# A change to a kernel

A Trainium2 kernel in raw Bass. Each change is traced through the code before it is run; then its result is given, and at the end why.

## The inputs

From the reference program:

~~~python
kernel_name = 'mk_early_fusion_d1_tok_img768_r4_2d7279'
~~~

The reference program's inputs, by name, type and shape:

~~~text
x: float32 [32, 3, 224, 224]
txt: float32 [32, 77, 192]
L0_tok_W: float32 [192, 768]
L0_tok_b: float32 [192]
L0_ffn_fc1_w: float32 [768, 192]
L0_ffn_fc1_b: float32 [768]
L0_ffn_fc2_w: float32 [192, 768]
L0_ffn_fc2_b: float32 [192]
L0_ffn_gate_pair: float32 [6, 2, 192]
L0_ffn_atom_in_w: float32 [5, 768, 192]
L0_ffn_atom_in_b: float32 [5, 768]
L0_ffn_atom_out_w: float32 [5, 192, 768]
L0_ffn_atom_out_b: float32 [5, 192]
L0_ffn_balance_bias: float32 [6, 2]
~~~

## The kernel

This version passes the check below. Parts that the changes do not touch are left out, as marked.

~~~python
from contextlib import ExitStack
import concourse.bass as bass
import concourse.mybir as mybir
ALU = mybir.AluOpType
ACT = mybir.ActivationFunctionType
AX = mybir.AxisListType
F32 = mybir.dt.float32
F16 = mybir.dt.float16
U32 = mybir.dt.uint32
ABSMAX = bass.bass_isa.ReduceOp.absmax
NB = 32
D = 192
NI = 196
S = 273
PD = 768
KP = PD // 128
HID = 768
KH = HID // 128
NCLS, NATOM = 6, 5
EPS = 1e-5
MB = NI - 128
MC = S - 256
GC = 7
PC = GC * MC
NC = -(-NB // GC)
PCL = (NB - (NC - 1) * GC) * MC
ONE, HI, HI2, LO2, LO1, VW = 1, 2, 194, 258, 322, 450
FLO2, FLO1, FW = 192, 256, 384
SCALE = D ** -0.5
SHIFT = 15 * 0.6931471805599453 - D ** 0.5
MASKED = -30000.0
TOP = 2.0 ** 14
COLS_A, COLS_B = S, S - 128
PCOL_B, PCOL_C, PCOLS = COLS_A, COLS_A + COLS_B, COLS_A + COLS_B + MC
N_STEP = NB * 2 // 4
PAIRS = [(0, 3), (0, 4), (1, 3), (1, 4), (2, 3), (2, 4)]
def atom_tokens(a):
    return (2 * a, 1, 2, 0) if a < 3 else (a - 3, 2, 3, 1)
def valid(n, last):
    return not isinstance(n, int) or 0 <= n < last
def after(n, least):
    return not isinstance(n, int) or n >= least
def build(nc, x, wtok, btok, txtb, txtc, fc1, b1, fc2, b2, gatew, gateb, ain1, ain2, abin,
          aout, about1, about2, out_ab, out_c, out_cls):
    split_c = nc.dram_tensor("split_c", [NC * PC, VW], F16).ap()
    attn_c = nc.dram_tensor("attn_c", [NC * PC, D], F32).ap()
    ctx = ExitStack()
    with ctx:
        def sb(name, shape, dt, within=ctx):
            return within.enter_context(nc.sbuf_tensor(name, shape, dt))
        def sem(name):
            return ctx.enter_context(nc.semaphore(name))
        bank = [ctx.enter_context(nc.psum_tensor(f"bank{b}", [128, 512], F32)) for b in range(8)]
# ... lines 54 to 56 left out
        ident = sb("ident", [128, 128], F16)
        ident32 = sb("ident32", [128, 128], F32)
        w1hi = sb("w1hi", [128, 2, HID], F16)
        w1lo = sb("w1lo", [128, 2, HID], F16)
        w2hi = sb("w2hi", [128, KH, D], F16)
        w2lo = sb("w2lo", [128, KH, D], F16)
        b1_sb = sb("b1_sb", [128, KH], F32)
        peak = sb("peak", [128, 3], F32)
# ... lines 65 to 71 left out
        x2 = sb("x2", [128, 2, 4, D], F32)
        v2 = sb("v2", [128, 2, 4, FW], F16)
        xt2 = sb("xt2", [128, 2, 3, 512], F16)
        st2 = sb("st2", [128, 4, 6], F32)
        mv2 = sb("mv2", [128, 4, 2], F32)
# ... lines 77 to 82 left out
        btok_sb = sb("btok_sb", [128, D], F32, actx)
        never = sb("never", [128, 128], F16, actx)
        v = sb("v", [128, 4, 2, VW], F16, actx)
        vcall = sb("vcall", [MC, NB, VW], F16, actx)
        vc = sb("vc", [MC, 2, VW], F16, actx)
        xt = sb("xt", [128, 2, 4, S + 1], F16, actx)
        ct = sb("ct", [128, 4, NC * PC], F16, actx)
        x32 = sb("x32", [128, 2, 2, D], F32, actx)
        p32 = sb("p32", [128, 2, PCOLS], F32, actx)
        phi = sb("phi", [128, 2, PCOLS], F16, actx)
        plo = sb("plo", [128, 2, PCOLS], F16, actx)
        xc32 = sb("xc32", [PC, NC, D], F32, actx)
        vcp = sb("vcp", [PC, NC, VW], F16, actx)
        ac = sb("ac", [MC, 2, D], F32, actx)
        st = sb("st", [128, 2, 6], F32, actx)
        mv = sb("mv", [128, 2, 2], F32, actx)
        ve = sb("ve", [128, 2], F32, actx)
        rstd = sb("rstd", [128, 2], F32, actx)
        stc = sb("stc", [PC, NC, 6], F32, actx)
        mvc = sb("mvc", [PC, NC, 2], F32, actx)
        vec = sb("vec", [PC, NC], F32, actx)
        rstdc = sb("rstdc", [PC, NC], F32, actx)
        rden = sb("rden", [128, 3], F32, actx)
        w1st = sb("w1st", [128, 2, HID], F32, actx)
# ... lines 107 to 109 left out
        g32 = sb("g32", [128, 3, 512], F32, bctx)
        ghi = sb("ghi", [128, 2, KH, 512], F16, bctx)
        glo = sb("glo", [128, 2, KH, 512], F16, bctx)
        acp = sb("acp", [PC, NC, D], F32, bctx)
        ain1_sb = sb("ain1_sb", [128, NATOM, HID], F32, bctx)
        ain2_sb = sb("ain2_sb", [64, NATOM, HID], F32, bctx)
# ... lines 116 to 118 left out
        about2_sb = sb("about2_sb", [64, NATOM], F32, bctx)
        hcls = sb("hcls", [96, 2, D], F32, bctx)
        xcls = sb("xcls", [96, 2, D], F32, bctx)
        gw_sb = sb("gw_sb", [96, 2, 2, D], F32, bctx)
        gb_sb = sb("gb_sb", [96, 2, 2], F32, bctx)
        scr = sb("scr", [96, D], F32, bctx)
        dots = sb("dots", [96, 2, 5], F32, bctx)
        sq = sb("sq", [96, 2, 3], F32, bctx)
        rn = sb("rn", [96, 2, 3], F32, bctx)
        lg = sb("lg", [96, 2, 8], F32, bctx)
        stk = sb("stk", [96, 2, 6], F32, bctx)
        mvk = sb("mvk", [96, 2, 2], F32, bctx)
        xct1 = sb("xct1", [128, NCLS, NB], F32, bctx)
        xct2 = sb("xct2", [64, NCLS, NB], F32, bctx)
        gt = sb("gt", [128, KH, 2, NCLS, NB], F32, bctx)
        cand1 = sb("cand1", [128, 2, NCLS, NB], F32, bctx)
        cand2 = sb("cand2", [64, 2, NCLS, NB], F32, bctx)
        ps_tok = [bank[0], bank[1]]
        ps_t = bank[2][:, :].bitcast(F16).rearrange("p (a k n) -> p a k n", a=2, k=4)
        ps_s = bank[3]
        ps_o, ps_oc = bank[4], bank[5]
        ps_t2 = [bank[b][:, :].bitcast(F16)[:, 0:768].rearrange("p (a k n) -> p a k n", a=2, k=3) for b in (2, 0)]
        ps_f1 = [bank[1], bank[6], bank[7]]
        ps_f2 = [bank[4], bank[5]]
        ps_ct = bank[3]
        ld_w = sem("ld_w")
        ld_x = [sem(f"ld_x{b}") for b in range(4)]
        ld_txtc = sem("ld_txtc")
        ld_txtb = [sem(f"ld_txtb{b}") for b in range(4)]
        ld_ffn = sem("ld_ffn")
        ld_split = sem("ld_split")
        st_split = sem("st_split")
        st_ac = [sem(f"st_ac{b}") for b in range(2)]
        ld_acp = sem("ld_acp")
        ld_atom = sem("ld_atom")
        ld_hcls = sem("ld_hcls")
        st_out = sem("st_out")
# ... lines 156 to 164 left out
        c_turned = sem("c_turned")
        c_kept = sem("c_kept")
        w_peak = sem("w_peak")
        w_peaks = sem("w_peaks")
# ... lines 169 to 171 left out
        tokb_done = sem("tokb_done")
        ha_ready = sem("ha_ready")
        hb_ready = sem("hb_ready")
        stat_done = sem("stat_done")
        mv_ready = sem("mv_ready")
# ... lines 177 to 180 left out
        vlo_ready = sem("vlo_ready")
        t_done = sem("t_done")
        xt_ready = sem("xt_ready")
        xtc_ready = sem("xtc_ready")
        vc_ready = sem("vc_ready")
        qk_done = sem("qk_done")
        p_exp = sem("p_exp")
        p_lo = sem("p_lo")
# ... lines 189 to 223 left out
        k_out = sem("k_out")
        def slots(eng, slot, between=None):
            for i in range(-2, 2):
                slot(0, i)
                if between and i == 0:
                    between()
            with eng.Fori(0, (NB - 4) // 4) as t:
                for c in range(2, 6):
                    slot(t, c)
            for i in range(NB - 2, NB):
                slot(0, i)
        last_step = N_STEP + 2
        def steps(eng, step, between=None):
            for s in range(-2, 2):
                step(0, s)
                if between and s == 1:
                    between()
            with eng.Fori(0, (N_STEP - 4) // 2) as t:
                for c in range(2, 4):
                    step(t, c)
            for s in range(N_STEP - 2, last_step + 1):
                step(0, s)
        def tiles(s):
            if isinstance(s, int) and s >= N_STEP:
                return (4, PC) if s == N_STEP else (1, PCL)
            return 4, 128
        def rows(s, k):
            if isinstance(s, int) and s >= N_STEP:
                return hc[0:tiles(s)[1], 4 * (s - N_STEP) + k, :]
            return h[:, s * 4 + k, :]
        def rows_all(s):
            n, m = tiles(s)
            if isinstance(s, int) and s >= N_STEP:
                return hc[0:m, 4 * (s - N_STEP):4 * (s - N_STEP) + n, :]
            return h[:, bass.ds(s * 4, 4), :]
        def tiles_before(s):
            return s * 4 if not isinstance(s, int) or s <= N_STEP + 1 else 4 * (N_STEP + 1) + 1
        def pairs_before(s):
            return s * 2 if not isinstance(s, int) or s <= N_STEP + 1 else 2 * (N_STEP + 1) + 1
        block = ctx.enter_context(nc.Block())
        @block.sync
        def _(eng):
# ... lines 266 to 272 left out
            eng.wait_ge(c_split, 2)
            eng.dma_start(split_c.rearrange("(c p) d -> p c d", p=PC), vcp[:, :, :]).then_inc(st_split, 16)
            eng.dma_start(x_sb[:, 2], x[2]).then_inc(ld_x[2], 16)
            eng.dma_start(x_sb[:, 3], x[3]).then_inc(ld_x[3], 16)
# ... lines 277 to 282 left out
            eng.dma_start(b2_sb[:, :], b2).then_inc(ld_ffn, 16)
            def slot(t, c):
                i = t * 4 + c
                if valid(i, NB) and valid(i + 6, NB) or isinstance(i, int) and -2 <= i < 0:
                    eng.wait_ge(tokb_done, i + 3)
                    eng.dma_start(x_sb[:, (c + 2) % 4], x[i + 6]).then_inc(ld_x[(c + 2) % 4], 16)
                if valid(i, NB):
                    eng.wait_ge(attn_added, 3 * (i + 1))
                    eng.dma_start(attn_c[bass.ds(i * MC, MC), :], ac[:, c % 2, :]).then_inc(st_ac[c % 2], 16)
                    if valid(i + 4, NB):
                        eng.dma_start(hs[MB:128, c % 4, 1, :], txtb[i + 4]).then_inc(ld_txtb[c % 4], 16)
            for i in range(-2, 2):
                slot(0, i)
            with eng.Fori(0, 6) as t:
                for c in range(2, 6):
                    slot(t, c)
            for i in range(26, NB):
                slot(0, i)
            for b in range(2):
                eng.wait_ge(st_ac[b], 16 * NB // 2)
            eng.dma_start(acp[:, 0:NC - 1, :],
                          attn_c[0:(NC - 1) * PC, :].rearrange("(c p) d -> p c d", p=PC)).then_inc(ld_acp, 16)
            eng.dma_start(acp[0:PCL, NC - 1, :], attn_c[(NC - 1) * PC:NB * MC, :]).then_inc(ld_acp, 16)
            for n in range(NCLS):
                eng.dma_start(hcls[32 * (n % 3):32 * (n % 3) + 32, n // 3, :],
                              h[n:n + 1, 0:2 * NB:2, :]).then_inc(ld_hcls, 16)
            eng.dma_start(gw_sb[:, :, :, :], gatew).then_inc(ld_hcls, 16)
            eng.dma_start(gb_sb[:, :, :], gateb).then_inc(ld_hcls, 16)
            for dst, src in ((ain1_sb[:, :, :], ain1), (ain2_sb[:, :, :], ain2), (abin_sb[:, :, :], abin),
                             (aout_sb[:, :, :, :], aout), (about1_sb[:, :], about1), (about2_sb[:, :], about2)):
                eng.dma_start(dst, src).then_inc(ld_atom, 16)
            def step(t, c):
                s = t * 2 + c
                if valid(s - 1, last_step):
                    n, m = tiles(s - 1)
                    eng.wait_ge(y_ready, tiles_before(s - 1) + n)
                    if isinstance(s, int) and s - 1 >= N_STEP:
                        g = 4 * (s - 1 - N_STEP)
                        dst = out_c[0:m, g:g + n, :]
                    else:
                        dst = out_ab[s - 1]
                    eng.dma_start(dst, rows_all(s - 1)).then_inc(st_out, 16)
            def class_out():
                eng.wait_ge(k_out, 4)
                eng.dma_start(out_cls, hcls[:, :, :]).then_inc(st_out, 16)
# ... lines 328 to 330 left out
        def _(eng):
            def tokens(t, c, half):
                n, b, m = t * 4 + c, c % 4, (128, MB)[half]
                if not valid(n, NB):
                    return
                if half == 0:
                    if isinstance(n, int) and n == 0:
                        eng.wait_ge(ld_w, 32)
                    eng.wait_ge(ld_x[b], (t + (c // 4 + 1)) * 16)
                if after(n, 1):
                    eng.wait_ge((ha_ready, hb_ready)[half], n)
                for k in range(KP):
                    mm = eng.matmul(ps_tok[half][0:m, 0:D], x_sb[:, b, k, 128 * half:128 * half + m],
                                    wtok_sb[:, k, :], start=(k == 0), stop=(k == KP - 1))
                mm.then_inc((toka_done, tokb_done)[half], 1)
            def turn(t, c):
                n, b = t * 4 + c, c % 4
                if not valid(n, NB):
                    return
                eng.wait_ge(vhi_ready, 2 * (n + 1))
                eng.wait_ge(vlo_ready, 2 * (n + 1))
                if after(n, 1):
                    eng.wait_ge(xt_ready, n)
                for a in range(2):
                    for k, src in enumerate(split_columns(v[:, b, a, :])):
                        mm = eng.transpose(ps_t[:, a, k, :], src, ident[:, :])
                mm.then_inc(t_done, 1)
            def split_columns(r):
                return r[:, HI:HI + 128], r[:, LO1:LO1 + 128], r[:, HI2:HI2 + 128], r[:, HI + 128:HI2 + 64]
            def product(out, b, t0, t1, s0, s1):
                X = xt[:, b]
                eng.matmul(out, X[:, 0, t0:t1], X[:, 0, s0:s1], start=True, stop=False)
                eng.matmul(out, X[:, 0, t0:t1], X[:, 1, s0:s1], start=False, stop=False)
                eng.matmul(out, X[:, 1, t0:t1], X[:, 0, s0:s1], start=False, stop=False)
                eng.matmul(out, X[:, 3, t0:t1], X[:, 2, s0:s1], start=False, stop=False)
                eng.matmul(out, X[64:128, 2, t0:t1], X[64:128, 3, s0:s1], start=False, stop=False)
            def scores(t, c):
                n, b = t * 4 + c, c % 2
                if not valid(n, NB):
                    return
                eng.wait_ge(xt_ready, n + 1)
                eng.wait_ge(xtc_ready, n + 1)
                if isinstance(n, int) and n == 0:
                    eng.wait_ge(masks_ready, 3)
                if after(n, 1):
                    eng.wait_ge(p_exp, 4 * n)
                for t0, t1, col, width in ((0, 128, 0, COLS_A), (128, 256, PCOL_B, COLS_B), (256, S, PCOL_C, MC)):
                    m = t1 - t0
                    product(ps_s[0:m, col:col + width], b, t0, t1, t0, S)
                    mm = eng.matmul(ps_s[0:m, col:col + m], ident[0:m, 0:m], never[0:m, 0:m],
                                    start=False, stop=True)
                mm.then_inc(qk_done, 1)
            def values(t, c):
                n, b, pb = t * 4 + c, c % 4, c % 2
                if not valid(n, NB):
                    return
                eng.wait_ge(p_exp, 4 * (n + 1))
                eng.wait_ge(p_lo, 2 * (n + 1))
                eng.wait_ge(vc_ready, n + 1)
                if after(n, 1):
                    eng.wait_ge(attn_added, 3 * n)
                blocks = ((128, 0), (128, PCOL_B - 128), (MC, PCOL_C - 256))
                for q, (s0, s1, out) in enumerate(((0, 128, ps_o[:, 0:D + 1]), (128, 256, ps_o[:, D + 1:2 * D + 2]),
                                                   (256, S, ps_oc[0:MC, 0:D + 1]))):
                    for r in range(q + 1):
                        m, col = blocks[r]
                        row = vc[:, pb, :] if r == 2 else v[:, b, r, :]
                        hi, lo = phi[0:m, pb, col + s0:col + s1], plo[0:m, pb, col + s0:col + s1]
                        eng.matmul(out, hi, row[:, ONE:HI2], start=(r == 0), stop=False)
                        eng.matmul(out, lo, row[:, ONE:HI2], start=False, stop=False)
                        eng.matmul(out[:, 129:D + 1], hi, row[:, LO2:LO1], start=False, stop=False)
                        mm = eng.matmul(out[:, 1:129], hi, row[:, LO1:VW], start=False, stop=(r == q))
                mm.then_inc(pv_done, 1)
            def turn_c():
                eng.wait_ge(masks_ready, 3)
                eng.wait_ge(c_split, 2)
                for g in range(NC):
                    if g:
                        eng.wait_ge(c_kept, g)
                    for k, src in enumerate(split_columns(vcp[:, g, :])):
                        mm = eng.transpose(ps_t[:, 0, k, 0:PC], src, ident[0:PC, 0:PC])
                    mm.then_inc(c_turned, 1)
                eng.wait_ge(c_kept, NC)
            def slot(t, c):
                tokens(t, c + 2, 0)
                turn(t, c + 1)
                if isinstance(t, int) and c == -2:
                    turn_c()
                tokens(t, c + 2, 1)
                scores(t, c + 1)
                values(t, c)
            slots(eng, slot)
            def turn2(t, c):
                s, b = t * 2 + c, c % 2
                if not valid(s, last_step):
                    return
                n, m = tiles(s)
                eng.wait_ge(v2hi_ready, s + 1)
                eng.wait_ge(v2lo_ready, 2 * (s + 1))
                if isinstance(s, int) and s == 0:
                    eng.wait_ge(attn_added, 3 * NB)
                if after(s, 1):
                    eng.wait_ge(xt2_ready, pairs_before(s))
                for k in range(n):
                    for j, src in enumerate((v2[0:m, b, k, 0:128], v2[0:m, b, k, FLO1:FW], v2[0:m, b, k, 128:FLO1])):
                        mm = eng.transpose(ps_t2[k // 2][:, k % 2, j, 0:m], src, ident[0:m, 0:m])
                    if k % 2 or k == n - 1:
                        mm.then_inc(t2_done, 1)
            def fc1_products(t, c):
                s, b = t * 2 + c, c % 2
                if not valid(s, last_step):
                    return
                n, m = tiles(s)
                N = n * m
# ... lines 445 to 447 left out
                X = xt2[:, b]
                for q in range(KH):
                    if after(s, 1) or q >= 3:
                        eng.wait_ge(gelu_done, s * KH + (q - 2))
                    out = ps_f1[q % 3][:, 0:N]
# ... lines 453 to 459 left out
            def fc2_products(t, c):
                s, b = t * 2 + c, c % 2
                if not valid(s, last_step):
                    return
                n, m = tiles(s)
                eng.wait_ge(ghi_ready, KH * (s + 1))
                eng.wait_ge(glo_ready, KH * (s + 1))
                if after(s, 1):
                    eng.wait_ge(y_ready, tiles_before(s))
                for k in range(n):
                    out = ps_f2[k // 2][0:m, D * (k % 2):D * (k % 2) + D]
                    for q in range(KH):
                        hi, lo = ghi[:, b, q, m * k:m * k + m], glo[:, b, q, m * k:m * k + m]
                        eng.matmul(out, hi, w2hi[:, q, :], start=(q == 0), stop=False)
                        eng.matmul(out, hi, w2lo[:, q, :], start=False, stop=False)
                        mm = eng.matmul(out, lo, w2hi[:, q, :], start=False, stop=(q == KH - 1))
                    if k % 2 or k == n - 1:
                        mm.then_inc(f2_done, 1)
            def step(t, c):
                turn2(t, c + 1)
                fc1_products(t, c)
                fc2_products(t, c - 1)
            def class_tokens():
                eng.wait_ge(k_xcls, 2)
                for j in range(2):
                    w = slice(96 * j, 96 * j + 96)
                    eng.transpose(ps_ct[:, w], xcls[:, j, 0:128], ident32[0:96, 0:96])
                    mm = eng.transpose(ps_ct[0:64, 192 + 96 * j:288 + 96 * j], xcls[:, j, 128:D],
                                       ident32[0:96, 0:96])
                mm.then_inc(k_turned, 1)
                eng.wait_ge(k_xct, 2)
                eng.wait_ge(ld_atom, 16 * 6)
                eng.wait_ge(gelu_done, 2 * KH)
                for a in range(NATOM):
                    n0, dn, n, _ = atom_tokens(a)
                    for q in range(KH):
# ... lines 496 to 500 left out
                        eng.matmul(out, ain1_sb[:, a, w], xct1[:, n0:n0 + dn * (n - 1) + 1:dn, :],
                                   start=True, stop=False)
                        mm = eng.matmul(out, ain2_sb[:, a, w], xct2[:, n0:n0 + dn * (n - 1) + 1:dn, :],
                                        start=False, stop=True)
                        if q % 3 == 2:
                            mm.then_inc(k_hid, 1)
                eng.wait_ge(k_gelu, NATOM * KH)
                for a in range(NATOM):
                    n0, dn, n, r = atom_tokens(a)
                    for half, (m, out) in enumerate(((128, ps_f1[0]), (64, ps_f1[1]))):
                        out = out[0:m, 0:384].rearrange("p (r n b) -> p r n b", r=2, n=NCLS)
                        for q in range(KH):
                            mm = eng.matmul(out[:, 1 - r, n0:n0 + dn * (n - 1) + 1:dn, :],
                                            aout_sb[:, a, q, 128 * half:128 * half + m],
                                            gt[:, q, 1 - r, n0:n0 + dn * (n - 1) + 1:dn, :],
                                            start=(q == 0), stop=(q == KH - 1))
                        mm.then_inc(k_cand, 1)
                eng.wait_ge(k_biased, 2 * NATOM)
                for j in range(2):
                    for r in range(2):
                        out = (ps_f1[2], ps_ct)[j][0:96, D * r:D * r + D]
                        eng.transpose(out[:, 0:128], cand1[:, r, 3 * j:3 * j + 3, :], ident32[:, :])
                        mm = eng.transpose(out[:, 128:D], cand2[:, r, 3 * j:3 * j + 3, :], ident32[0:64, 0:64])
                    mm.then_inc(k_back, 1)
                eng.wait_ge(k_out, 4)
            steps(eng, step, class_tokens)
        @block.scalar
        def _(eng):
            eng.wait_ge(c_norm, NC)
            eng.copy(vcp[:, :, HI:HI2], xc32[:, :, :]).then_inc(c_hi, 1)
            eng.copy(vcp[:, :, HI2:LO2], xc32[:, :, 128:D]).then_inc(c_hi, 1)
            def slot(t, c):
                n, b = t * 4 + (c + 1), (c + 1) % 2
                if valid(n, NB):
                    eng.wait_ge(qk_done, n + 1)
                    if after(n, 2):
                        eng.wait_ge(p_lo, 2 * (n - 1))
                        eng.wait_ge(pv_done, n - 1)
                    for dst in (p32, phi):
                        for m, c0, c1 in ((128, 0, PCOL_C), (MC, PCOL_C, PCOLS)):
                            eng.activation(dst[0:m, b, c0:c1], ps_s[0:m, c0:c1], ACT.Exp, bias=shift[0:m, 0:1],
                                           scale=SCALE).then_inc(p_exp, 1)
                n, b = t * 4 + (c + 2), (c + 2) % 4
                if valid(n, NB):
                    eng.wait_ge(x32_ready, 2 * (n + 1))
                    if after(n, 4):
                        eng.wait_ge(pv_done, n - 3)
                    eng.copy(v[:, b, :, HI:HI2], x32[:, c % 2, :, :]).then_inc(vhi_ready, 1)
                    eng.copy(v[:, b, :, HI2:LO2], x32[:, c % 2, :, 128:D]).then_inc(vhi_ready, 1)
            slots(eng, slot)
            def gelu(t, c, q):
                s = t * 2 + c
                N = tiles(s)[0] * tiles(s)[1]
                eng.wait_ge(f1_done, s * KH + (q + 1))
                if after(s, 1) or q >= 3:
                    eng.wait_ge(glo_ready, s * KH + (q - 2))
                eng.activation(g32[:, q % 3, 0:N], ps_f1[q % 3][:, 0:N], ACT.Gelu, bias=b1_sb[:, q:q + 1],
                               scale=down[:, 0:1]).then_inc(gelu_done, 1)
            def gelu_hi(t, c, q):
                s = t * 2 + c
                N = tiles(s)[0] * tiles(s)[1]
                eng.wait_ge(gelu_done, s * KH + (q + 1))
                if q == 0 and after(s, 2):
                    eng.wait_ge(f2_done, pairs_before(s - 1))
                eng.activation(ghi[:, c % 2, q, 0:N], g32[:, q % 3, 0:N], ACT.Copy,
                               scale=up[:, 3:4]).then_inc(ghi_ready, 1)
            def step(t, c):
                s = t * 2 + c
# ... lines 569 to 575 left out
                if valid(n, last_step):
                    k, m = tiles(n)
                    eng.wait_ge(x2_ready, tiles_before(n) + k)
                    if after(n, 2):
                        eng.wait_ge(t2_done, pairs_before(n - 1))
                    eng.copy(v2[0:m, c % 2, 0:k, 0:D], x2[0:m, c % 2, 0:k, :]).then_inc(v2hi_ready, 1)
            def class_tokens():
                eng.wait_ge(ld_atom, 16 * 6)
                for a in range(NATOM):
                    n0, dn, n, r = atom_tokens(a)
                    for q in range(KH):
                        eng.wait_ge(k_hid, 2 * a + q // 3 + 1)
                        src = ps_f1[(2 * a + q // 3) % 3][:, 96 * (q % 3):96 * (q % 3) + NB * n]
                        eng.activation(gt[:, q, r, n0:n0 + dn * (n - 1) + 1:dn, :],
                                       src.rearrange("p (n b) -> p n b", b=NB), ACT.Gelu,
                                       bias=abin_sb[:, a, q:q + 1]).then_inc(k_gelu, 1)
                eng.wait_ge(k_abs, 2)
                eng.activation(lg[:, :, 3], lg[:, :, 2], ACT.Tanh, scale=0.5).then_inc(k_tanh, 1)
                for a in range(NATOM):
                    n0, dn, n, r = atom_tokens(a)
                    for half, (m, src, dst, bias) in enumerate(((128, ps_f1[0], cand1, about1_sb),
                                                                (64, ps_f1[1], cand2, about2_sb))):
                        eng.wait_ge(k_cand, 2 * NATOM)
                        src = src[0:m, 0:384].rearrange("p (r n b) -> p r n b", r=2, n=NCLS)
                        eng.activation(dst[:, 1 - r, n0:n0 + dn * (n - 1) + 1:dn, :],
                                       src[:, 1 - r, n0:n0 + dn * (n - 1) + 1:dn, :], ACT.Identity,
                                       bias=bias[:, a:a + 1]).then_inc(k_biased, 1)
            steps(eng, step, class_tokens)
        @block.gpsimd
        def _(eng):
            eng.memset(half_neg[:, :], -0.5).then_inc(const_ready, 1)
            eng.memset(eps[:, :], EPS).then_inc(const_ready, 1)
            eng.memset(shift[:, :], SHIFT).then_inc(const_ready, 1)
            eng.memset(ident[:, :], 0.0).then_inc(const_ready, 1)
            eng.memset(ident32[:, :], 0.0).then_inc(const_ready, 1)
            eng.memset(never[:, :], 0.0).then_inc(const_ready, 1)
# ... lines 612 to 615 left out
            eng.wait_ge(const_ready, 10)
            eng.affine_select(out=ident[:, :], in_=ident[:, :], compare_op=ALU.not_equal, fill=1.0,
                              base=0, pattern=[[-1, 128]], channel_multiplier=1).then_inc(masks_ready, 1)
            eng.affine_select(out=ident32[:, :], in_=ident32[:, :], compare_op=ALU.not_equal, fill=1.0,
# ... lines 620 to 622 left out
            eng.wait_ge(c_mv, NC)
            eng.tensor_tensor(vec[:, :], mvc[:, :, 1], eps[0:PC, 0:NC], ALU.add).then_inc(c_ve, 1)
            eng.wait_ge(c_ve, 1)
            eng.tensor_tensor(rstdc[:, :], vec[:, :], half_neg[0:PC, 0:NC], ALU.pow).then_inc(c_rstd, 1)
            eng.wait_ge(c_hi, 2)
            eng.tensor_tensor(vcp[:, :, LO1:VW], xc32[:, :, 0:128], vcp[:, :, HI:HI + 128],
                              ALU.subtract).then_inc(c_split, 1)
            eng.tensor_tensor(vcp[:, :, LO2:LO1], xc32[:, :, 128:D], vcp[:, :, HI2:LO2],
                              ALU.subtract).then_inc(c_split, 1)
            def slot(t, c):
                n, b = t * 4 + (c + 1), (c + 1) % 2
                if valid(n, NB):
                    if isinstance(n, int) and n == 0:
                        eng.wait_ge(c_kept, NC)
                        eng.wait_ge(ld_split, 16)
                    if after(n, 2):
                        eng.wait_ge(qk_done, n - 1)
                    eng.tensor_copy(xt[:, b, :, 256:S], ct[:, :, bass.ds(n * MC, MC)]).then_inc(xtc_ready, 1)
                    if after(n, 2):
                        eng.wait_ge(pv_done, n - 1)
                    eng.tensor_copy(vc[:, b, :], vcall[:, n, :]).then_inc(vc_ready, 1)
                n, b = t * 4 + (c + 2), (c + 2) % 4
                if valid(n, NB):
                    eng.wait_ge(mv_ready, 2 * (n + 1))
                    eng.tensor_tensor(ve[:, :], mv[:, :, 1], eps[:, 0:2], ALU.add).then_inc(ve_ready, 1)
                    eng.wait_ge(ve_ready, n + 1)
                    eng.tensor_tensor(rstd[:, :], ve[:, :], half_neg[:, 0:2], ALU.pow).then_inc(rstd_ready, 1)
                    eng.wait_ge(vhi_ready, 2 * (n + 1))
                    eng.tensor_tensor(v[:, b, :, LO1:VW], x32[:, c % 2, :, 0:128], v[:, b, :, HI:HI + 128],
                                      ALU.subtract).then_inc(vlo_ready, 1)
                    eng.tensor_tensor(v[:, b, :, LO2:LO1], x32[:, c % 2, :, 128:D], v[:, b, :, HI2:LO2],
                                      ALU.subtract).then_inc(vlo_ready, 1)
            def weight_peaks():
                eng.wait_ge(w_peak, 3)
                eng.partition_all_reduce(peaks[:, 0:3], peak[:, :], 128, ABSMAX).then_inc(w_peaks, 1)
            slots(eng, slot, weight_peaks)
            def step(t, c):
                n, b = t * 2 + (c + 2), c % 2
                if not valid(n, last_step):
                    return
                k, m = tiles(n)
# ... lines 664 to 677 left out
            def class_rows():
                eng.wait_ge(k_dve, 4)
                eng.tensor_tensor(lg[:, :, 0], mvk[:, :, 1], eps[0:96, 0:2], ALU.add).then_inc(k_ve, 1)
                eng.wait_ge(k_ve, 1)
                eng.tensor_tensor(lg[:, :, 1], lg[:, :, 0], half_neg[0:96, 0:2], ALU.pow).then_inc(k_rstd, 1)
                eng.wait_ge(k_gates, 1)
                eng.tensor_tensor(rn[:, :, :], sq[:, :, :],
                                  half_neg[0:96, 0:6].rearrange("p (a b) -> p a b", a=2), ALU.pow).then_inc(k_rn, 1)
            steps(eng, step, class_rows)
        @block.vector
        def _(eng):
            eng.wait_ge(ld_txtc, 16)
            for g in range(NC):
                eng.bn_stats(stc[:, g, :], hc[:, g, :]).then_inc(c_stat, 1)
            for g in range(NC):
                eng.wait_ge(c_stat, g + 1)
                eng.bn_aggr(mvc[:, g, :], stc[:, g, :]).then_inc(c_mv, 1)
            eng.wait_ge(c_rstd, 1)
            for g in range(NC):
                eng.tensor_scalar(xc32[:, g, :], hc[:, g, :], mvc[:, g, 0:1], rstdc[:, g:g + 1],
                                  ALU.subtract, ALU.mult).then_inc(c_norm, 1)
            def keep_c():
                for g in range(NC):
                    eng.wait_ge(c_turned, g + 1)
                    eng.tensor_copy(ct[:, :, PC * g:PC * g + PC], ps_t[:, 0, :, 0:PC]).then_inc(c_kept, 1)
            def low_probs(t, c):
                n, b = t * 4 + c, c % 2
                if not valid(n, NB):
                    return
                eng.wait_ge(p_exp, 4 * (n + 1))
                if after(n, 2):
                    eng.wait_ge(pv_done, n - 1)
                for m, c0, c1 in ((128, 0, PCOL_C), (MC, PCOL_C, PCOLS)):
                    eng.tensor_tensor(plo[0:m, b, c0:c1], p32[0:m, b, c0:c1], phi[0:m, b, c0:c1],
                                      ALU.subtract).then_inc(p_lo, 1)
            def add_bias(t, c, half):
                n, b, m = t * 4 + c, c % 4, (128, MB)[half]
                if not valid(n, NB):
                    return
                done, ready = ((toka_done, ha_ready), (tokb_done, hb_ready))[half]
                eng.wait_ge(done, n + 1)
                eng.tensor_tensor(hs[0:m, b, half, :], ps_tok[half][0:m, 0:D], btok_sb[0:m, :],
                                  ALU.add).then_inc(ready, 1)
                if half:
                    eng.wait_ge(ld_txtb[b], (t + (c // 4 + 1)) * 16)
                eng.wait_ge(ready, n + 1)
                eng.bn_stats(st[:, half, :], hs[:, b, half, :]).then_inc(stat_done, 1)
            def aggregate(t, c, half):
                if valid(t * 4 + c, NB):
                    eng.bn_aggr(mv[:, half, :], st[:, half, :]).then_inc(mv_ready, 1)
            def statistics_there(t, c, half):
                n = t * 4 + c
                if valid(n, NB):
                    eng.wait_ge(stat_done, n * 2 + (half + 1))
            def keep_columns(t, c):
                n, b = t * 4 + c, c % 2
                if not valid(n, NB):
                    return
                eng.wait_ge(t_done, n + 1)
                if after(n, 2):
                    eng.wait_ge(qk_done, n - 1)
                eng.tensor_copy(xt[:, b, :, 0:256].rearrange("p k (a n) -> p a k n", a=2),
                                ps_t[:, :, :, :]).then_inc(xt_ready, 1)
            def normalise(t, c):
                n, b = t * 4 + c, c % 2
                if not valid(n, NB):
                    return
                eng.wait_ge(mv_ready, 2 * (n + 1))
                eng.wait_ge(rstd_ready, n + 1)
                if after(n, 2):
                    eng.wait_ge(vlo_ready, 2 * (n - 1))
                for a in range(2):
                    eng.tensor_scalar(x32[:, b, a, :], hs[:, c % 4, a, :], mv[:, a, 0:1], rstd[:, a:a + 1],
                                      ALU.subtract, ALU.mult).then_inc(x32_ready, 1)
            def add_attention(t, c):
                n, b = t * 4 + c, c % 2
                if not valid(n, NB):
                    return
                eng.wait_ge(pv_done, n + 1)
                eng.reciprocal(rden[:, 0:2], ps_o[:, 0:D + 2:D + 1]).then_inc(rden_ready, 1)
                eng.reciprocal(rden[0:MC, 2:3], ps_oc[0:MC, 0:1]).then_inc(rden_ready, 1)
                eng.wait_ge(rden_ready, 2 * (n + 1))
                for a in range(2):
                    eng.scalar_tensor_tensor(h[:, n * 2 + a, :], ps_o[:, (D + 1) * a + 1:(D + 1) * (a + 1)],
                                             rden[:, a:a + 1], hs[:, c % 4, a, :],
                                             ALU.mult, ALU.add).then_inc(attn_added, 1)
                if after(n, 2):
                    eng.wait_ge(st_ac[b], (t * 2 + c // 2) * 16)
                eng.tensor_scalar(ac[:, b, :], ps_oc[0:MC, 1:D + 1], rden[0:MC, 2:3], None,
                                  ALU.mult).then_inc(attn_added, 1)
            def slot(t, c):
                add_bias(t, c + 2, 0)
                if isinstance(t, int) and c == -2:
                    keep_c()
                statistics_there(t, c + 2, 0)
                keep_columns(t, c + 1)
                aggregate(t, c + 2, 0)
                add_bias(t, c + 2, 1)
                statistics_there(t, c + 2, 1)
                low_probs(t, c)
                aggregate(t, c + 2, 1)
                normalise(t, c + 2)
                add_attention(t, c)
            def split_weights():
                eng.wait_ge(ld_ffn, 64)
                eng.tensor_reduce(peak[:, 0:1], w1st[:, :, :], AX.XY, ALU.max, apply_absolute_value=True).then_inc(w_peak, 1)
                eng.tensor_reduce(peak[:, 1:2], b1_sb[:, :], AX.X, ALU.max, apply_absolute_value=True).then_inc(w_peak, 1)
                eng.tensor_reduce(peak[:, 2:3], w2st[:, :, :], AX.XY, ALU.max, apply_absolute_value=True).then_inc(w_peak, 1)
                eng.wait_ge(w_peaks, 1)
                eng.scalar_tensor_tensor(peaks[:, 3:4], peaks[:, 0:1], float(D), peaks[:, 1:2],
                                         ALU.mult, ALU.add).then_inc(w_pow, 1)
                eng.wait_ge(w_pow, 1)
                eng.tensor_scalar(peaks[:, :], peaks[:, :], 2.0 ** -60, None, ALU.max).then_inc(w_pow, 1)
                eng.wait_ge(w_pow, 2)
                eng.tensor_scalar(pow2[:, :].bitcast(U32), peaks[:, :].bitcast(U32), 0x7F800000, None,
                                  ALU.bitwise_and).then_inc(w_pow, 1)
                eng.wait_ge(w_pow, 3)
                eng.tensor_scalar(down[:, :], pow2[:, :], 1 / TOP, None, ALU.mult).then_inc(w_pow, 1)
                eng.wait_ge(w_pow, 4)
                eng.reciprocal(up[:, :], down[:, :]).then_inc(w_pow, 1)
                eng.wait_ge(w_pow, 5)
                eng.tensor_tensor(down[:, 1:2], down[:, 2:3], down[:, 3:4], ALU.mult).then_inc(w_pow, 1)
                eng.wait_ge(w_pow, 6)
                for src, hi, lo, k in ((w1st, w1hi, w1lo, 0), (w2st, w2hi, w2lo, 2)):
                    eng.tensor_scalar(hi[:, :, :], src[:, :, :], up[:, k:k + 1], None, ALU.mult).then_inc(w_split, 1)
                for n, (src, hi, lo, k) in enumerate(((w1st, w1hi, w1lo, 0), (w2st, w2hi, w2lo, 2))):
                    eng.wait_ge(w_split, n + 1)
                    eng.scalar_tensor_tensor(lo[:, :, :], src[:, :, :], up[:, k:k + 1], hi[:, :, :],
                                             ALU.mult, ALU.subtract).then_inc(w_split, 1)
            slots(eng, slot, split_weights)
            eng.wait_ge(attn_added, 3 * NB)
            def statistics(t, c):
                s = t * 2 + c
                if not valid(s, last_step):
                    return
                n, m = tiles(s)
# ... lines 814 to 823 left out
            def aggregate2(t, c):
                s = t * 2 + c
                if not valid(s, last_step):
                    return
                n, m = tiles(s)
                for k in range(n):
                    eng.bn_aggr(mv2[0:m, k, :], st2[0:m, k, :]).then_inc(mv2_ready, 1)
            def normalise2(t, c):
                s, b = t * 2 + c, c % 2
                if not valid(s, last_step):
                    return
                n, m = tiles(s)
                eng.wait_ge(mv2_ready, tiles_before(s) + n)
                eng.wait_ge(rstd2_ready, s + 1)
                if after(s, 2):
                    eng.wait_ge(v2lo_ready, 2 * (s - 1))
                for k in range(n):
                    eng.tensor_scalar(x2[0:m, b, k, :], rows(s, k), mv2[0:m, k, 0:1], rstd2[0:m, k:k + 1],
                                      ALU.subtract, ALU.mult).then_inc(x2_ready, 1)
            def keep_columns2(t, c):
                s, b = t * 2 + c, c % 2
                if not valid(s, last_step):
                    return
                n, m = tiles(s)
                if after(s, 2):
                    eng.wait_ge(f1_done, (s - 1) * KH)
                for j in range((n + 1) // 2):
                    w = min(2, n - 2 * j)
                    eng.wait_ge(t2_done, pairs_before(s) + (j + 1))
                    eng.tensor_copy(xt2[:, b, :, 2 * m * j:2 * m * j + w * m].rearrange("p k (a n) -> p a k n", a=w),
                                    ps_t2[j][:, 0:w, :, 0:m]).then_inc(xt2_ready, 1)
            def low_gelu(t, c, q):
                s = t * 2 + c
                if not valid(s, last_step):
                    return
                N = tiles(s)[0] * tiles(s)[1]
                eng.wait_ge(ghi_ready, s * KH + (q + 1))
                if q == 0 and after(s, 2):
                    eng.wait_ge(f2_done, pairs_before(s - 1))
                eng.scalar_tensor_tensor(glo[:, c % 2, q, 0:N], g32[:, q % 3, 0:N], up[:, 3:4],
                                         ghi[:, c % 2, q, 0:N], ALU.mult, ALU.subtract).then_inc(glo_ready, 1)
            def outputs(t, c):
                s = t * 2 + c
                if not valid(s, last_step):
                    return
                n, m = tiles(s)
                eng.wait_ge(h2b_ready, s + 1)
                for k in range(n):
                    if k % 2 == 0:
                        eng.wait_ge(f2_done, pairs_before(s) + (k // 2 + 1))
                    eng.scalar_tensor_tensor(rows(s, k), ps_f2[k // 2][0:m, D * (k % 2):D * (k % 2) + D],
                                             down[0:m, 1:2], rows(s, k), ALU.mult, ALU.add).then_inc(y_ready, 1)
            def step(t, c):
                statistics(t, c + 2)
                keep_columns2(t, c + 1)
                aggregate2(t, c + 2)
                for q in range(3):
                    low_gelu(t, c, q)
                normalise2(t, c + 2)
                for q in range(3, KH):
                    low_gelu(t, c, q)
                outputs(t, c - 1)
# ... lines 886 to 914 left out
                def linked(ins):
                    link[0] += 1
                    ins.then_inc(k_dve, 1)
                    eng.wait_ge(k_dve, link[0])
# ... lines 919 to 939 left out
_OUT_AB = (N_STEP, 128, 4, D)
_OUT_C = (PC, NC, D)
_OUT_CLS = (96, 2, D)
def kernel(**inputs):
# ... lines 944 to 956 left out
    def per_class(w):
        w = w.reshape(2, 3, 1, *w.shape[1:]).swapaxes(0, 1)
        w = np.broadcast_to(w, (3, 2, NB) + w.shape[3:])
        return w.swapaxes(1, 2).reshape(96, 2, *w.shape[3:])
# ... lines 961 to 981 left out
    for name, val in laid.items():
        val = np.ascontiguousarray(val)
        arrays[f"in_{name}"] = val
        args.append(nc.dram_tensor(f"in_{name}", val.shape, mb.dt.from_np(val.dtype), kind="ExternalInput").ap())
    for name, shape in (("ab", _OUT_AB), ("c", _OUT_C), ("cls", _OUT_CLS)):
        args.append(nc.dram_tensor(f"out_{name}", shape, F32, kind="ExternalOutput").ap())
# ... lines 988 to 996 left out
~~~

## The check

Each version is built for the chip and then run in the instruction-level simulator with its race detector on. The run must end, and the outputs must be finite and agree with the reference within bounds. A version can fail by a data race, a semaphore race, a deadlock, NaN or inf, wrong values, a read of memory that it has not written, or a refusal by the build. The simulator fills memory that was never written with NaN and refuses most reads of bytes that still belong to an earlier tile.

## Change 1, to the kernel above

~~~diff
--- before.py
+++ after.py
@@ -134,7 +134,7 @@
         cand1 = sb("cand1", [128, 2, NCLS, NB], F32, bctx)
         cand2 = sb("cand2", [64, 2, NCLS, NB], F32, bctx)
         ps_tok = [bank[0], bank[1]]
-        ps_t = bank[2][:, :].bitcast(F16).rearrange("p (a k n) -> p a k n", a=2, k=4)
+        ps_t = [bank[b][:, :].bitcast(F16)[:, 0:512].rearrange("p (k n) -> p k n", k=4) for b in (2, 6, 7)]
         ps_s = bank[3]
         ps_o, ps_oc = bank[4], bank[5]
         ps_t2 = [bank[b][:, :].bitcast(F16)[:, 0:768].rearrange("p (a k n) -> p a k n", a=2, k=3) for b in (2, 0)]
@@ -350,10 +350,10 @@
                 eng.wait_ge(vhi_ready, 2 * (n + 1))
                 eng.wait_ge(vlo_ready, 2 * (n + 1))
                 if after(n, 1):
-                    eng.wait_ge(xt_ready, n)
+                    eng.wait_ge(xt_ready, 2 * n)
                 for a in range(2):
                     for k, src in enumerate(split_columns(v[:, b, a, :])):
-                        mm = eng.transpose(ps_t[:, a, k, :], src, ident[:, :])
+                        mm = eng.transpose(ps_t[a][:, k, :], src, ident[:, :])
                 mm.then_inc(t_done, 1)
             def split_columns(r):
                 return r[:, HI:HI + 128], r[:, LO1:LO1 + 128], r[:, HI2:HI2 + 128], r[:, HI + 128:HI2 + 64]
@@ -368,7 +368,7 @@
                 n, b = t * 4 + c, c % 2
                 if not valid(n, NB):
                     return
-                eng.wait_ge(xt_ready, n + 1)
+                eng.wait_ge(xt_ready, 2 * (n + 1))
                 eng.wait_ge(xtc_ready, n + 1)
                 if isinstance(n, int) and n == 0:
                     eng.wait_ge(masks_ready, 3)
@@ -408,17 +408,17 @@
                     if g:
                         eng.wait_ge(c_kept, g)
                     for k, src in enumerate(split_columns(vcp[:, g, :])):
-                        mm = eng.transpose(ps_t[:, 0, k, 0:PC], src, ident[0:PC, 0:PC])
+                        mm = eng.transpose(ps_t[0][:, k, 0:PC], src, ident[0:PC, 0:PC])
                     mm.then_inc(c_turned, 1)
                 eng.wait_ge(c_kept, NC)
             def slot(t, c):
                 tokens(t, c + 2, 0)
+                tokens(t, c + 2, 1)
                 turn(t, c + 1)
                 if isinstance(t, int) and c == -2:
                     turn_c()
-                tokens(t, c + 2, 1)
+                values(t, c)
                 scores(t, c + 1)
-                values(t, c)
             slots(eng, slot)
             def turn2(t, c):
                 s, b = t * 2 + c, c % 2
@@ -529,8 +529,16 @@
             eng.wait_ge(c_norm, NC)
             eng.copy(vcp[:, :, HI:HI2], xc32[:, :, :]).then_inc(c_hi, 1)
             eng.copy(vcp[:, :, HI2:LO2], xc32[:, :, 128:D]).then_inc(c_hi, 1)
-            def slot(t, c):
-                n, b = t * 4 + (c + 1), (c + 1) % 2
+            def keep_columns_b(t, c):
+                n, b = t * 4 + c, c % 2
+                if not valid(n, NB):
+                    return
+                eng.wait_ge(t_done, n + 1)
+                if after(n, 2):
+                    eng.wait_ge(qk_done, n - 1)
+                eng.copy(xt[:, b, :, 128:256], ps_t[1][:, :, :]).then_inc(xt_ready, 1)
+            def exponents(t, c):
+                n, b = t * 4 + c, c % 2
                 if valid(n, NB):
                     eng.wait_ge(qk_done, n + 1)
                     if after(n, 2):
@@ -540,13 +548,18 @@
                         for m, c0, c1 in ((128, 0, PCOL_C), (MC, PCOL_C, PCOLS)):
                             eng.activation(dst[0:m, b, c0:c1], ps_s[0:m, c0:c1], ACT.Exp, bias=shift[0:m, 0:1],
                                            scale=SCALE).then_inc(p_exp, 1)
-                n, b = t * 4 + (c + 2), (c + 2) % 4
+            def high_parts(t, c):
+                n, b = t * 4 + c, c % 4
                 if valid(n, NB):
                     eng.wait_ge(x32_ready, 2 * (n + 1))
                     if after(n, 4):
                         eng.wait_ge(pv_done, n - 3)
                     eng.copy(v[:, b, :, HI:HI2], x32[:, c % 2, :, :]).then_inc(vhi_ready, 1)
                     eng.copy(v[:, b, :, HI2:LO2], x32[:, c % 2, :, 128:D]).then_inc(vhi_ready, 1)
+            def slot(t, c):
+                keep_columns_b(t, c + 1)
+                high_parts(t, c + 2)
+                exponents(t, c + 1)
             slots(eng, slot)
             def gelu(t, c, q):
                 s = t * 2 + c
@@ -699,7 +712,7 @@
             def keep_c():
                 for g in range(NC):
                     eng.wait_ge(c_turned, g + 1)
-                    eng.tensor_copy(ct[:, :, PC * g:PC * g + PC], ps_t[:, 0, :, 0:PC]).then_inc(c_kept, 1)
+                    eng.tensor_copy(ct[:, :, PC * g:PC * g + PC], ps_t[0][:, :, 0:PC]).then_inc(c_kept, 1)
             def low_probs(t, c):
                 n, b = t * 4 + c, c % 2
                 if not valid(n, NB):
@@ -718,9 +731,13 @@
                 eng.wait_ge(done, n + 1)
                 eng.tensor_tensor(hs[0:m, b, half, :], ps_tok[half][0:m, 0:D], btok_sb[0:m, :],
                                   ALU.add).then_inc(ready, 1)
+            def statistics1(t, c, half):
+                n, b = t * 4 + c, c % 4
+                if not valid(n, NB):
+                    return
                 if half:
                     eng.wait_ge(ld_txtb[b], (t + (c // 4 + 1)) * 16)
-                eng.wait_ge(ready, n + 1)
+                eng.wait_ge((ha_ready, hb_ready)[half], n + 1)
                 eng.bn_stats(st[:, half, :], hs[:, b, half, :]).then_inc(stat_done, 1)
             def aggregate(t, c, half):
                 if valid(t * 4 + c, NB):
@@ -736,8 +753,7 @@
                 eng.wait_ge(t_done, n + 1)
                 if after(n, 2):
                     eng.wait_ge(qk_done, n - 1)
-                eng.tensor_copy(xt[:, b, :, 0:256].rearrange("p k (a n) -> p a k n", a=2),
-                                ps_t[:, :, :, :]).then_inc(xt_ready, 1)
+                eng.tensor_copy(xt[:, b, :, 0:128], ps_t[0][:, :, :]).then_inc(xt_ready, 1)
             def normalise(t, c):
                 n, b = t * 4 + c, c % 2
                 if not valid(n, NB):
@@ -749,13 +765,17 @@
                 for a in range(2):
                     eng.tensor_scalar(x32[:, b, a, :], hs[:, c % 4, a, :], mv[:, a, 0:1], rstd[:, a:a + 1],
                                       ALU.subtract, ALU.mult).then_inc(x32_ready, 1)
-            def add_attention(t, c):
-                n, b = t * 4 + c, c % 2
+            def denominators(t, c):
+                n = t * 4 + c
                 if not valid(n, NB):
                     return
                 eng.wait_ge(pv_done, n + 1)
                 eng.reciprocal(rden[:, 0:2], ps_o[:, 0:D + 2:D + 1]).then_inc(rden_ready, 1)
                 eng.reciprocal(rden[0:MC, 2:3], ps_oc[0:MC, 0:1]).then_inc(rden_ready, 1)
+            def add_attention(t, c):
+                n, b = t * 4 + c, c % 2
+                if not valid(n, NB):
+                    return
                 eng.wait_ge(rden_ready, 2 * (n + 1))
                 for a in range(2):
                     eng.scalar_tensor_tensor(h[:, n * 2 + a, :], ps_o[:, (D + 1) * a + 1:(D + 1) * (a + 1)],
@@ -766,16 +786,19 @@
                 eng.tensor_scalar(ac[:, b, :], ps_oc[0:MC, 1:D + 1], rden[0:MC, 2:3], None,
                                   ALU.mult).then_inc(attn_added, 1)
             def slot(t, c):
+                low_probs(t, c)
                 add_bias(t, c + 2, 0)
+                statistics1(t, c + 2, 0)
+                statistics_there(t, c + 2, 0)
+                add_bias(t, c + 2, 1)
+                aggregate(t, c + 2, 0)
+                statistics1(t, c + 2, 1)
                 if isinstance(t, int) and c == -2:
                     keep_c()
-                statistics_there(t, c + 2, 0)
+                statistics_there(t, c + 2, 1)
                 keep_columns(t, c + 1)
-                aggregate(t, c + 2, 0)
-                add_bias(t, c + 2, 1)
-                statistics_there(t, c + 2, 1)
-                low_probs(t, c)
                 aggregate(t, c + 2, 1)
+                denominators(t, c)
                 normalise(t, c + 2)
                 add_attention(t, c)
             def split_weights():
~~~

### Trace

1. The hunks, in order.
- `ps_t` becomes three fp16 views [128, 4, 128] on banks 2, 6 and 7.
- PE `turn`: waits `xt_ready >= 2n`; half `a` goes to `ps_t[a]` (banks 2 and 6).
- PE `scores`: waits `xt_ready >= 2(n+1)`.
- PE `turn_c` writes `ps_t[0]`. The PE slot order becomes tokens 0, tokens 1, turn, values, scores.
- ScalarE: the new `keep_columns_b` copies `ps_t[1]` to `xt[:, b, :, 128:256]` and increments `xt_ready`. The order is keep_columns_b(c+1), high_parts(c+2), exponents(c+1).
- VectorE `keep_c` reads `ps_t[0]`.
- `add_bias` is split, and `statistics1` takes the `bn_stats`.
- `keep_columns` copies only `xt[:, b, :, 0:128]`.
- `denominators` is split from `add_attention`, and the VectorE slot is reordered.

2. Shapes and operands. A bank as fp16 has 1024 columns, and `[:, 0:512]` with k=4 gives [128, 4, 128]. The targets `xt[:, b, :, 0:128]` and `xt[:, b, :, 128:256]` have the same shape, and half a=1 still lands in columns 128..255. ScalarE may read PSUM at element-aligned addresses. Its SBUF target starts at fp16 element offsets, which is aligned. `turn` writes all four k of `ps_t[1]` before `t_done`, so the copy reads written bytes. The operands are legal.

3. Can the two readers collide in a bank? The Trainium skill, page "PSUM — Partial Sum Buffer", states that two engines on one bank and quadrant at once raise an error, reads against reads included. VectorE reads bank 2 and ScalarE reads bank 6, so they are apart. Bank 6 is next written as `ps_f1[1]`. Part of `fc1_products` is left out. The PE queue reaches it only after `scores(31)` waited for `xt_ready >= 64`, which includes the last ScalarE copy.

4. Is `xt_ready` ambiguous with two producers? Both copies of image n wait for `t_done >= n+1`. `turn(n+1)` waits for `xt_ready >= 2(n+1)` before it produces `t_done = n+2`.
- n=0: the count 2 can only be the VectorE and ScalarE copies of image 0, since image 1's copies need `t_done >= 2`.
- n=15: 32 is reached by the copies of images 0..15 and no others.
- n=31: the final value is 64.
All waits are at even values, and each is met by one fixed set of increments. That wait also keeps `turn(n+1)` off banks 2 and 6 until both reads are complete.

5. Overwrite of `xt[:, b]` by ScalarE. `scores(n-2)` reads the same slot. `eng.wait_ge(qk_done, n - 1)` in `keep_columns_b` means images 0..n-2 are scored, and the increment sits on the last matmul. The three writers use columns 0:128, 128:256 and 256:273, which are disjoint.

6. Deadlock, slot -2.
- PE: tokens(0,0), tokens(0,1), `turn_c`.
- VectorE: add_bias and statistics for image 0 need only `toka_done`, `tokb_done` and `ld_txtb[0]`. Then `keep_c` answers `c_turned`, then aggregate(0,1) runs.
- GpSimd: slot -2 skips n=-1 and gives `rstd` after `mv_ready >= 2`.
- VectorE normalise(0), ScalarE high_parts(0) and GpSimd `vlo_ready = 2` follow.
Every wait in this slot is met.

7. Slot -1. tokens(1,·) need `ha_ready` and `hb_ready >= 1`, both from slot -2. `turn(0)` needs `vhi_ready` and `vlo_ready >= 2`, also given there. Both copies then run. `scores(0)` needs `xt_ready >= 2` and `xtc_ready >= 1`. GpSimd gives the latter first in its slot, after `c_kept` and `ld_split`. VectorE reaches keep_columns(0) after add_bias(1,·), whose tokens precede `turn(0)` on PE. ScalarE runs high_parts(1) after normalise(1), and normalise(1) needs nothing from ScalarE in this slot. exponents(0) comes last.

8. A general slot i, for example i=10.
- VectorE low_probs(10) needs `p_exp >= 44`, from ScalarE's slot 9, and `pv_done >= 9`.
- PE values(10) needs `p_lo >= 22` (first in VectorE's slot 10), `vc_ready >= 11` (GpSimd slot 9) and `attn_added >= 30` (VectorE slot 9).
- scores(11) needs `xt_ready >= 24`, `xtc_ready >= 12` and `p_exp >= 44`. GpSimd's `xt` copy waits for `qk_done >= 10`, given in slot 8.
- GpSimd's `vc` copy waits for `pv_done >= 10`, from values(9) in slot 9.
- denominators(10) needs `pv_done >= 11`. values(10) waits on nothing later in VectorE's slot.
- ScalarE high_parts(12) needs normalise(12), which follows denominators(10). exponents(11) comes after it, and only slot 11 needs that result.
- Sync: the load of x[i+6] waits for `tokb_done >= i+3`, produced in slot i. tokens in slot i use x[i+2], issued four slots earlier.
- Slots 30 and 31 drop the invalid parts: values(31) needs `p_exp >= 128`, from exponents(31) in slot 30.
The dependencies all point backwards, so no cycle forms.

9. The statistics buffers `st`, `mv` and `ve`.
- aggregate(n,half) follows `statistics_there`, which waits for `stat_done >= 2n+half+1`.
- `bn_stats(st[:, half])` of image n+1 overwrites what aggregate(n) read. normalise(n) in the earlier slot waited for `mv_ready >= 2(n+1)`, so those reads are complete.
- aggregate(n+1,0) overwrites `mv`, which GpSimd read for `ve`. normalise(n) waited for `rstd_ready >= n+1`, which follows `ve_ready`.
- normalise(n) also read `mv` on VectorE. Next comes add_attention, then add_bias(n+1,0), whose completion is awaited by `ha_ready` before aggregate(n+1,0). The same PSUM page says the VectorE queue is strict FIFO.
- `statistics1` keeps both the `ld_txtb[b]` wait and the ready wait that left `add_bias`.

10. `rden`, `hs` and banks 0, 1, 4, 5.
- add_attention waits for `rden_ready >= 2(n+1)` before reading `rden`.
- denominators(n+1) waits for `pv_done >= n+2`, and values(n+1) waited for `attn_added >= 3(n+1)`. The earlier reads of `rden`, `ps_o` and `ps_oc` are therefore finished.
- tokens(n,1) still waits for `hb_ready >= n` before writing bank 1.
- add_bias(i+2) writes `hs` slot (i+2)%4, last read by add_attention(i-2). That read is covered through denominators(i-1)'s `pv_done >= i` and `attn_added >= 3(i-1)`.

11. `ps_s`, `phi`, `v` and `x32` under the new order.
- scores(n) waits for `p_exp >= 4n` before writing bank 3.
- exponents keeps its `p_lo` and `pv_done` waits.
- high_parts(n) overwrites `v` slot n%4 after `pv_done >= n-3`. values(n-4) follows turn(n-4) on PE, where matmuls complete in program order.
- normalise waits for `vlo_ready >= 2(n-1)`, and GpSimd's subtract waited for `vhi_ready`.
- `turn_c` ends with `c_kept >= NC` before `turn(0)` reuses bank 2.
Each guard survives the reordering.

12. Weighing. No fault follows from the printed lines. The riskiest new element is `xt_ready` incremented by two engines, together with ScalarE's read of bank 6. `eng.wait_ge(xt_ready, 2 * n)` in `turn` closes both: only even counts are awaited, and the next pair cannot start before it passes. A semaphore-race report is the remaining, smaller possibility. The forecast is a pass.

Verdict before the run: it passes the check (chance of passing: 82 in 100).

### Result

The version passed the check.

## Why change 1 passed

A near version failed with a data race:

~~~text
PsumBankConflict: PSUM bank conflict (core 0): DVE READ(bank2) and the earlier Activation READ(bank2) both use PSUM bank 2, partitions 0-31, and nothing orders them: the earlier instruction is Activation instruction #5 and engine DVE is only synchronized with Activation instructions through #4.
Prior Instruction I-2131 : ACT TensorCopy wait:S[t_done]>=1 out=[dt.float16@xt_set+128:[[2192, 128], [274, 4], [1, 128]]] in=[dt.float16@bank2_set+512:[[1024, 128], [1, 512]]]  update:S[xt_ready]++1
Current Instruction I-3053 : DVE TensorCopy wait:S[t_done]>=1 out=[dt.float16@xt_set:[[2192, 128], [274, 4], [1, 128]]] in=[dt.float16@bank2_set:[[1024, 128], [1, 512]]]  update:S[xt_ready]++1
~~~

From that version to this one (the hunks that bear on the fault; 2 others are left out):

~~~diff
--- before.py
+++ after.py
@@ -135,5 +135,5 @@
         cand2 = sb("cand2", [64, 2, NCLS, NB], F32, bctx)
         ps_tok = [bank[0], bank[1]]
-        ps_t = bank[2][:, :].bitcast(F16).rearrange("p (a k n) -> p a k n", a=2, k=4)
+        ps_t = [bank[b][:, :].bitcast(F16)[:, 0:512].rearrange("p (k n) -> p k n", k=4) for b in (2, 6, 7)]
         ps_s = bank[3]
         ps_o, ps_oc = bank[4], bank[5]
@@ -354,5 +354,5 @@
                 for a in range(2):
                     for k, src in enumerate(split_columns(v[:, b, a, :])):
-                        mm = eng.transpose(ps_t[:, a, k, :], src, ident[:, :])
+                        mm = eng.transpose(ps_t[a][:, k, :], src, ident[:, :])
                 mm.then_inc(t_done, 1)
             def split_columns(r):
@@ -537,5 +537,5 @@
                 if after(n, 2):
                     eng.wait_ge(qk_done, n - 1)
-                eng.copy(xt[:, b, :, 128:256], ps_t[:, 1]).then_inc(xt_ready, 1)
+                eng.copy(xt[:, b, :, 128:256], ps_t[1][:, :, :]).then_inc(xt_ready, 1)
             def exponents(t, c):
                 n, b = t * 4 + c, c % 2
@@ -754,5 +754,5 @@
                 if after(n, 2):
                     eng.wait_ge(qk_done, n - 1)
-                eng.tensor_copy(xt[:, b, :, 0:128], ps_t[:, 0]).then_inc(xt_ready, 1)
+                eng.tensor_copy(xt[:, b, :, 0:128], ps_t[0][:, :, :]).then_inc(xt_ready, 1)
             def normalise(t, c):
                 n, b = t * 4 + c, c % 2
~~~

The riskiest point is that ScalarE and VectorE now both copy the transposed columns out of PSUM. Both copies start on `eng.wait_ge(t_done, n + 1)`, and nothing orders one against the other.

The rule comes from the Trainium skill, page "PSUM — Partial Sum Buffer": two engines on one bank and quadrant at once collide, even read against read and on disjoint columns.

The near version kept both halves in bank 2. Its message names the pair: I-2131 (ACT, `bank2_set+512`, the read of `ps_t[:, 1]`) and I-3053 (DVE, `bank2_set`, the read of `ps_t[:, 0]`). Each waits only on `t_done>=1`. The kernel before the change was safe in that bank because a single VectorE `tensor_copy` read all of it.

The line that keeps this version right is `ps_t = [...] for b in (2, 6, 7)`. `turn` writes `ps_t[a]`, VectorE reads `ps_t[0]` (bank 2) and ScalarE reads `ps_t[1]` (bank 6). `eng.wait_ge(xt_ready, 2 * n)` then keeps the next transposes out of both banks until both copies are complete. By the same page, an overlap of the near version's reads on a chip raises the collision error and can return wrong data. Neither version was run on a chip.

The trace in hindsight. The forecast was right. Step 3 decided it: it applied the read-against-read bank rule and placed the two readers on banks 2 and 6. Two statements are loose. Step 3 calls `ps_f1[1]` the next write to bank 6, which holds only after the last image; before that the next write is `turn(n+1)`, which step 4 covers. Step 9 leaves out `low_probs`, which runs between `add_attention` and `add_bias(n+1,0)` and does not touch `mv`. Step 12 ranked the two-producer `xt_ready` first, while the near version failed on bank separation. The pass settles that doubt for the simulator: it reported no semaphore race on the even waits up to 64. Step 3 noted the left-out part of `fc1_products` and rested on `scores(31)` instead. Step 9 inferred from the FIFO statement that `normalise`'s read of `mv` was complete.

To carry over. When a copy out of PSUM is split between ScalarE and VectorE behind the same semaphore, check that the two parts lie in different banks or quadrants, since disjoint columns of one bank still collide. Then recount every wait on the semaphore that both copies increment.
